# A change to a kernel

A Trainium2 kernel in raw Bass. Each change is traced through the code before it is run; then its result is given, and at the end why.

## The inputs

From the reference program:

~~~python
kernel_name = 'mk_seq_preln_d1_jaxref_r8_47c918'
_drawn_inputs = setup_inputs
def setup_inputs(seed: int=0):
    np.random.seed(seed)
    _w = jnp.asarray
    def _L0_attn_setup():
        import jax, jax.numpy as jnp
        import numpy as np
        import math
        N_HEADS = 16
        def rotate_half(x):
            x1 = x[..., :x.shape[-1] // 2]
            x2 = x[..., x.shape[-1] // 2:]
            return jnp.concatenate([-x2, x1], axis=-1)
        key = jax.random.key(seed)
        ks = jax.random.split(key, 3)
        B, S, D = (2, 256, 256)
        x = jax.random.normal(ks[0], (B, S, D), dtype=jnp.float32)
        w_qkv = jax.random.normal(ks[1], (D, 3 * D), dtype=jnp.float32) * (1.0 / math.sqrt(D))
        b_qkv = jnp.zeros((3 * D,), dtype=jnp.float32)
        w_o = jax.random.normal(ks[2], (D, D), dtype=jnp.float32) * (1.0 / math.sqrt(D))
        b_o = jnp.zeros((D,), dtype=jnp.float32)
        return {'x': x, 'w_qkv': w_qkv, 'b_qkv': b_qkv, 'w_o': w_o, 'b_o': b_o}
    _L0_attn_in = _L0_attn_setup()
    def _L0_ffn_setup():
        import jax, jax.numpy as jnp
        import numpy as np
        B, S, D_IN, D_OUT = (4, 256, 256, 256)
        EPS = 1e-10
        key = jax.random.key(seed)
        kx, kw, kb = jax.random.split(key, 3)
        x = jax.random.normal(kx, (B, S, D_IN), dtype=jnp.float32)
        weight = jax.random.normal(kw, (D_OUT, D_IN), dtype=jnp.float32) * 0.02
        bias = jax.random.normal(kb, (D_OUT,), dtype=jnp.float32) * 0.02
        return {'x': x, 'weight': weight, 'bias': bias}
    _L0_ffn_in = _L0_ffn_setup()
    _d = {'L0_attn_x': _L0_attn_in['x'], 'L0_attn_w_qkv': _L0_attn_in['w_qkv'], 'L0_attn_b_qkv': _L0_attn_in['b_qkv'], 'L0_attn_w_o': _L0_attn_in['w_o'], 'L0_attn_b_o': _L0_attn_in['b_o'], 'L0_ffn_weight': _L0_ffn_in['weight'], 'L0_ffn_bias': _L0_ffn_in['bias']}
    _x0 = _d['L0_attn_x']
    _d['L0_attn_x'] = jax.random.normal(jax.random.fold_in(jax.random.key(seed), 1), (8, 256, 256), dtype=_x0.dtype)
    del _x0
    return _d
def setup_inputs(seed=0):
    import zlib
    import numpy as np
    out = dict(_drawn_inputs(seed))
    spreads = {'L0_attn_b_qkv': (0.0, 0.1), 'L0_attn_b_o': (0.0, 0.1)}
    factors = {'L0_ffn_bias': 2.938}
    for name, (base, spread) in spreads.items():
        noise = np.random.default_rng([zlib.crc32(name.encode()), seed]).standard_normal(out[name].shape)
        drawn = base * np.exp(spread * noise) if base else spread * noise
        out[name] = jnp.asarray(drawn.astype(out[name].dtype))
    for name, factor in factors.items():
        out[name] = (out[name] * factor).astype(out[name].dtype)
    return out
~~~

## The kernel

This version passes the check below. Parts that the changes do not touch are left out, as marked.

~~~python
from contextlib import ExitStack
import numpy as np
import concourse.bass as bass
from concourse import mybir
F32 = mybir.dt.float32
F32R = mybir.dt.float32r
BF16 = mybir.dt.bfloat16
ALU = mybir.AluOpType
ACT = mybir.ActivationFunctionType
AX = mybir.AxisListType
P = 128
B, S, D = 8, 256, 256
H, HD = 16, 16
T = S // P
C = D // P
HALF = HD // 2
QK = 2 * D
ROWS = 64
PROD = 3 * HD
PAIRS = H // 2
G = H // 4
VW = 32
FILLS = 3 * G
EPS = 1e-5
TERNARY_EPS = 1e-10
MASKED = -9e15
# ... lines 27 to 32 stand in the diff
    def number(self):
        return self.pair * 2 + self.c
    def count(self, per, n):
        least = per * self.c + n
        if isinstance(self.pair, int):
            return least
        assert least > 0
        return self.pair * (2 * per) + least
    def slot_count(self, per, n):
        least = per * (self.c // 2) + n
        if isinstance(self.pair, int):
            return least
        assert least > 0
        return self.pair * per + least
def wait(eng, sem, value):
    if not isinstance(value, int) or value > 0:
        eng.wait_ge(sem, value)
# ... lines 50 to 58 left out
def layer_kernel(nc, x, w_qkv, b_qkv, w_o, b_o, w_f, b_f, consts, out):
    ctx = ExitStack()
    with ctx:
        def sb(name, shape, dt=F32):
            return ctx.enter_context(nc.sbuf_tensor(name, shape, dt))
        def sem(name):
            return ctx.enter_context(nc.semaphore(name))
        const = sb("const", [P, C_END])
        tab = const[:, C_TAB:C_ID].rearrange("p (t n) -> p t n", t=T)
        ident = const[:, C_ID:C_MASK]
# ... lines 69 to 71 left out
        wqk_h = sb("wqk_h", [P, C, QK], F32R)
        wqk_l = sb("wqk_l", [P, C, QK], F32R)
        wv_h = sb("wv_h", [P, C, D], F32R)
        wv_l = sb("wv_l", [P, C, D], F32R)
        wo = sb("wo", [P, C, D])
# ... lines 77 to 79 left out
        wf_t = sb("wf_t", [P, C, D])
# ... lines 81 to 83 left out
        bias = sb("bias", [2, 5 * D])
        bias_h = sb("bias_h", [2, 5 * D])
        bias_l = sb("bias_l", [2, 5 * D])
# ... lines 87 to 93 stand in the diff
        minus_half = sb("minus_half", [P, T])
        xn = sb("xn", [P, T, D])
        xn_h = sb("xn_h", [P, C, S], F32R)
        xn_l = sb("xn_l", [P, C, S], F32R)
# ... lines 98 to 100 left out
        q_parts = sb("q_parts", [P, T, H, ROWS], F32R)
        k_parts = sb("k_parts", [P, T, H, ROWS], F32R)
# ... lines 103 to 107 left out
        max_t = sb("max_t", [2 * H, S])
        probs = [sb(f"probs{i}", [P, FILLS // 2, 512]) for i in range(2)]
        o_t = [sb(f"o_t{i}", [P, 2, 512]) for i in range(2)]
        rsum = sb("rsum", [P, T, H])
        attn = sb("attn", [P, T, H, HD])
        attn_t = sb("attn_t", [P, C, S])
        x2 = sb("x2", [P, T, D])
        stats2 = sb("stats2", [P, T, 6])
        mean_var2 = sb("mean_var2", [P, T, 2])
# ... lines 117 to 123 stand in the diff
        scoret_ps = [bank(f"scoret_ps{i}") for i in range(2)]
        pv_ps = bank("pv_ps")
        a0_ps = bank("a0_ps")
        a1_ps = bank("a1_ps")
        c_ps = bank("c_ps")
        consts_in, wqkv_in, w_in, bias_in = (sem(n) for n in ("consts_in", "wqkv_in", "w_in", "bias_in"))
        x_in = [sem(f"x_in{i}") for i in range(3)]
        memsets = sem("memsets")
        dve_passed, pool_passed = sem("dve_passed"), sem("pool_passed")
        masks_made = sem("masks_made")
        wh_made, wl_made = sem("wh_made"), sem("wl_made")
        bias_h_made, bias_made = sem("bias_h_made"), sem("bias_made")
        wf_step, wf_sum_ps, wf_ready, wft_ps, wft_made = (
            sem(n) for n in ("wf_step", "wf_sum_ps", "wf_ready", "wft_ps", "wft_made"))
        stats_step = sem("stats_step")
        var_made = sem("var_made")
        rstd_step, rstd_made = sem("rstd_step"), sem("rstd_made")
        xn_made = sem("xn_made")
        xnt_ps = sem("xnt_ps")
        xnh_made, xnl_made = sem("xnh_made"), sem("xnl_made")
        qk_ps, v_ps = sem("qk_ps"), sem("v_ps")
        rope_mul = sem("rope_mul")
        rope_made = sem("rope_made")
# ... lines 147 to 153 stand in the diff
        maxt_ps, maxt_made = sem("maxt_ps"), sem("maxt_made")
        max_rows = [sem(f"max_rows{i}") for i in range(2)]
        scoret_done = sem("scoret_done")
        exp_done = sem("exp_done")
        causal_done = sem("causal_done")
        pv_done = sem("pv_done")
        o_made = sem("o_made")
        ot_ps = sem("ot_ps")
        rsum_made, attn_made = sem("rsum_made"), sem("attn_made")
        attnt_ps, attnt_made = sem("attnt_ps"), sem("attnt_made")
        proj_ps, x2_made = sem("proj_ps"), sem("x2_made")
        stats2_step, var2_made = sem("stats2_step"), sem("var2_made")
        rstd2_step, rstd2_made = sem("rstd2_step"), sem("rstd2_made")
        xn2_made, xn2t_ps, xn2t_made = sem("xn2_made"), sem("xn2t_ps"), sem("xn2t_made")
        ffn_ps, y_made = sem("ffn_ps"), sem("y_made")
# ... lines 169 to 181 stand in the diff
        def scoret_fill(n):
# ... lines 183 to 189 stand in the diff
            sp.dma_start(xs[:, 0], x[0].rearrange("(t p) d -> p t d", p=P)).then_inc(x_in[0], 16)
            sp.dma_start(const[:], consts).then_inc(consts_in, 16)
            sp.dma_start(wqkv[:], w_qkv.rearrange("(c p) n -> p c n", p=P)).then_inc(wqkv_in, 16)
            for part, b, n in ((0, b_qkv, 3 * D), (3 * D, b_o, D), (4 * D, b_f, D)):
                for r in range(2):
                    sp.dma_start(bias[r:r + 1, part:part + n], b.rearrange("(a n) -> a n", a=1)).then_inc(bias_in, 16)
            sp.dma_start(xs[:, 1], x[1].rearrange("(t p) d -> p t d", p=P)).then_inc(x_in[1], 16)
            sp.dma_start(wo[:], w_o.rearrange("(c p) n -> p c n", p=P)).then_inc(w_in, 16)
# ... lines 198 to 204 stand in the diff
                        for r in range(2):
                            row = ROWS * r + PROD + part
                            src = part * H + r * PAIRS
                            sp.dma_start(q_t[b.slot][row:row + 1, :, :].bitcast(F32),
                                         max_t[src:src + PAIRS, :]).then_inc(max_rows[b.slot], 16)
# ... lines 210 to 221 stand in the diff
                nc.gpsimd.memset(v[i][:, :, :, HD:VW], 1.0).then_inc(memsets, 1)
            nc.gpsimd.memset(q_parts[:, :, :, PROD:ROWS].bitcast(F32), 0.0).then_inc(memsets, 1)
            nc.gpsimd.memset(k_parts[:, :, :, PROD:PROD + 2].bitcast(F32), 1.0).then_inc(memsets, 1)
            nc.gpsimd.memset(k_parts[:, :, :, PROD + 2:ROWS].bitcast(F32), 0.0).then_inc(memsets, 1)
            def inverse_deviation(dst, mv, var_sem, step_sem, made_sem, s):
                wait_apart(pool, var_sem, s.count(1, 1), pool_passed)
                nc.gpsimd.tensor_scalar(dst[:, 0], mv[:, :, 1], 1.0, EPS, ALU.mult, ALU.add).then_inc(step_sem, 1)
                wait(pool, step_sem, s.count(1, 1))
                nc.gpsimd.tensor_tensor(dst[:, 1], dst[:, 0], minus_half[:], ALU.pow).then_inc(made_sem, 1)
            def rope_sum(a, t):
                wait(pool, rope_mul, a.count(2, t + 1))
                wait(pool, low_made, a.count(2, t - 1))
                for half in range(2):
                    dst = roped[:, t, :, :, half * HALF:(half + 1) * HALF].rearrange("p h w i -> p (h w) i")
                    cos = rope_c[:, t, half * D:(half + 1) * D].rearrange("p (n i) -> p n i", i=HALF)
                    sin = rope_s[:, t, half * D:(half + 1) * D].rearrange("p (n i) -> p n i", i=HALF)
                    last = nc.gpsimd.tensor_tensor(dst, cos, sin, ALU.add)
                    if half == 0:
                        last.then_inc(rope_made, 1)
                last.then_inc(rope_made, 1)
            def low_parts(a, t):
                wait(pool, high_made, a.count(2, t + 1))
                nc.gpsimd.tensor_tensor(q_parts[:, t, :, HD:2 * HD], roped[:, t, :, 0, :],
# ... lines 245 to 276 stand in the diff
            act.wait_ge(wqkv_in, 16)
            for c in range(C):
                w = wqkv[:, c, :].rearrange("p (h w s i) -> p h w s i", h=H, w=3, s=2)
                for s in range(2):
                    dst = wqk_h[:, c, s * D:(s + 1) * D].rearrange("p (h w i) -> p h w i", h=H, w=2)
                    nc.scalar.copy(dst, w[:, :, 0:2, s, :]).then_inc(wh_made, 1)
                nc.scalar.copy(wv_h[:, c, :].rearrange("p (h d) -> p h d", h=H),
                               wqkv[:, c, :].rearrange("p (h n) -> p h n", h=H)[:, :, 2 * HD:]).then_inc(wh_made, 1)
            act.wait_ge(bias_in, 16 * 6)
            nc.scalar.copy(bias_hr[:], bias[:]).then_inc(bias_h_made, 1)
            def max_t_copy(b):
                wait(act, maxt_ps, b.count(1, 1))
# ... lines 289 to 295 stand in the diff
                nc.scalar.copy(q_parts[:, t].rearrange("p h (r d) -> p h r d", r=4)[:, :, 0:3:2, :],
                               spread(roped[:, t, :, 0, :], 2, 2))
                nc.scalar.copy(k_parts[:, t, :, 0:2 * HD].rearrange("p h (r d) -> p h r d", r=2),
                               spread(roped[:, t, :, 1, :], 2, 2)).then_inc(high_made, 1)
# ... lines 300 to 349 stand in the diff
            def normalise(dst, src, mv, rs, made):
                for t in range(T):
                    last = nc.vector.tensor_scalar(dst[:, t], src[t], mv[:, t, 0:1], rs[:, 1, t:t + 1],
                                                   ALU.subtract, ALU.mult)
                last.then_inc(made, 1)
            def statistics(s, st, mv, src, step, made):
                for t in range(T):
                    nc.vector.bn_stats(st[:, t], src[t]).then_inc(step, 1)
                for t in range(T):
                    wait_apart(dve, step, s.count(T, t + 1), dve_passed)
                    last = nc.vector.bn_aggr(mv[:, t], st[:, t])
                last.then_inc(made, 1)
            def x_tiles(a):
                return [xs[:, a.number(), t, :] for t in range(T)]
# ... lines 364 to 425 left out
            def rope_products(a, t):
# ... lines 427 to 433 left out
                for half in range(2):
                    other = 1 - half
                    last = nc.vector.tensor_tensor(
                        rope_s[:, t, half * D:(half + 1) * D].rearrange("p (n i) -> p n i", i=HD),
                        src[:, other * D:(other + 1) * D].rearrange("p (n i) -> p n i", i=HD),
                        spread(tab[:, t, TAB_SIN + half * HD:TAB_SIN + (half + 1) * HD], 1, n // 2), ALU.mult)
# ... lines 440 to 451 stand in the diff
                                            score_ps[r][:].rearrange("p (h k) -> p h k", k=keys),
                                            AX.X, ALU.max, negate=True).then_inc(max_done, 1)
            def split_maxima(b):
                view = neg_max[:].rearrange("p t r u -> p t (r u)")
                dst = max_parts
                wait(dve, max_done, b.count(FILLS, FILLS))
                wait(dve, maxt_ps, b.count(1, 0))
                nc.vector.tensor_copy(dst[:, :, 0], view).then_inc(maxh_made, 1)
                wait(dve, maxh_made, b.count(1, 1))
                nc.vector.tensor_tensor(dst[:, :, 1], view, dst[:, :, 0].bitcast(F32), ALU.subtract).then_inc(max_split, 1)
            def o_copy(b, half):
                wait(dve, pv_done, b.count(G, 2 * half + 2))
# ... lines 464 to 529 stand in the diff
            mm = nc.tensor.matmul
            def transposed(dst, src, sig, value=1):
                for c in range(C):
                    for t in range(T):
                        last = nc.tensor.transpose(dst[:, c * S + t * P:c * S + (t + 1) * P],
                                                   src[:, t, c * P:(c + 1) * P], ident)
# ... lines 536 to 542 stand in the diff
                transposed(c_ps, wf_up, wft_ps)
            def project(a, dst, wh, wl, cols, bias_from, t, sig):
                n = cols.stop - cols.start
                mm(dst[:, cols], ones_r[:], bias_rows[:, bias_from:bias_from + n], start=True, stop=False)
                for c in range(C):
                    toks = slice(t * P, (t + 1) * P)
                    for xpart, wpart in ((xn_h, wh), (xn_h, wl), (xn_l, wh)):
                        last = mm(dst[:, cols], xpart[:, c, toks], wpart[:, c, :], start=False,
# ... lines 551 to 595 stand in the diff
                    mm(diagonal, ident_bf[:], mask_bf[:, 0:len(pairs), :], start=True, stop=False,
                       skip_group_check=True)
                    rows = slice(ROWS * r, ROWS * r + PROD)
                    for i, u in enumerate(pairs):
                        last = mm(dst[:, i * keys:(i + 1) * keys], q_t[a.slot][rows, u, t * P:(t + 1) * P],
                                  k_t[a.slot][rows, u, 0:keys], start=False, stop=u == pairs[-1],
                                  skip_group_check=True)
# ... lines 603 to 617 stand in the diff
                    rows = slice(ROWS * r, ROWS * (r + 1))
                    for i, u in enumerate(pairs):
                        last = mm(scoret_ps[r][:, i * width:(i + 1) * width],
                                  k_t[b.slot][rows, u, t * P:(t + 1) * P],
# ... lines 622 to 631 stand in the diff
                    for i in range(4):
                        u, r = i // 2, i % 2
                        if t == 0:
                            src = pr[:, 4 * e + r, u * S:(u + 1) * S]
                        else:
                            src = pr[:, 2 + r, (2 * e + u) * P:(2 * e + u + 1) * P]
                        last = mm(pv_ps[VW * i:VW * (i + 1), base + t * P:base + S], v[b.slot][:, t, 4 * g + i, :],
                                  src, start=t == 0, stop=t == 1)
                last.then_inc(pv_done, 1)
# ... lines 641 to 651 stand in the diff
                for t in range(T):
                    cols = slice(t * D, (t + 1) * D)
                    mm(c_ps[:, cols], ones_r[:], bias_rows[:, bias_from:bias_from + D], start=True, stop=False)
                    for c in range(C):
# ... lines 656 to 712 stand in the diff
    freq = np.arange(S, dtype=np.float32)[:, None] * inv_freq.astype(np.float32)[None, :]
    for_x, for_rotated = np.sin(freq), np.cos(freq)
# ... lines 715 to 729 left out
def kernel(**inputs):
# ... lines 731 to 735 left out
    args = [nc.dram_tensor(name, a.shape, mybir.dt.from_np(a.dtype), kind="ExternalInput").ap()
            for name, a in arrays.items()]
    args.append(nc.dram_tensor("out_y", (B, S, D), F32, kind="ExternalOutput").ap())
# ... lines 739 to 741 left out
~~~

## The check

Each version is built for the chip and then run in the instruction-level simulator with its race detector on. The run must end, and the outputs must be finite and agree with the reference within bounds. A version can fail by a data race, a semaphore race, a deadlock, NaN or inf, wrong values, a read of memory that it has not written, or a refusal by the build. The simulator fills memory that was never written with NaN and refuses most reads of bytes that still belong to an earlier tile. The race detector takes semaphore waits and drains, with what follows from them, as order. Queue order serves between TensorE's matmuls and transposes, except in the row-tile case below; on another engine it does not order a compute instruction's write after an earlier compute instruction's read, whatever the distance. It also counts as data races, when nothing orders them, two engines on one PSUM bank and 32-partition quadrant, reads included; two matmuls from different row tiles of one tiling mode into one bank and quadrant; and two Pool instructions in which different Q7 cores both read or both write the same 16 partitions, the cores being counted from each operand's start partition. A wait on an engine's compute instruction covers its earlier compute instructions. Most reads of SBUF or PSUM bytes last written under another tensor's name are refused, padding included.

## Change 1, to the kernel above

~~~diff
--- before.py
+++ after.py
@@ -27,6 +27,9 @@
 TAB_COS, TAB_SIN = 0, HD
 TAB = HD + 2 * HD
 C_TAB, C_ID, C_MASK, C_SEL, C_END = 0, T * TAB, T * TAB + P, T * TAB + 2 * P, T * TAB + 2 * P + 2
+def do(seq, step, *args):
+    if seq:
+        step(seq, *args)
 class Seq:
     def __init__(self, c, pair=0):
         self.c, self.pair, self.slot = c, pair, c % 2
@@ -87,7 +90,7 @@
         bias_hr = sb("bias_hr", [2, 5 * D], F32R)
         bias_rows = sb("bias_rows", [2, 5 * D], F32R)
         ones_r = sb("ones_r", [2, P], F32R)
-        xs = sb("xs", [P, B, T, D])
+        xs = sb("xs", [P, B + 1, T, D])
         stats = sb("stats", [P, T, 6])
         mean_var = sb("mean_var", [P, T, 2])
         rstd = sb("rstd", [P, 2, T])
@@ -117,7 +120,6 @@
         rstd2 = sb("rstd2", [P, 2, T])
         xn2 = sb("xn2", [P, T, D])
         xn2_t = sb("xn2_t", [P, C, S])
-        y = sb("y", [P, B, T, D])
         def bank(name):
             return ctx.enter_context(nc.psum_tensor(name, [P, 512], F32))
         score_ps = [bank(f"score_ps{i}") for i in range(2)]
@@ -147,7 +149,7 @@
         high_made, low_made = sem("high_made"), sem("low_made")
         v_made = sem("v_made")
         qkt_ps = sem("qkt_ps")
-        qkt_even, qkt_odd = sem("qkt_even"), sem("qkt_odd")
+        qkt_act, qkt_dve = sem("qkt_act"), sem("qkt_dve")
         score_done = sem("score_done")
         max_done = sem("max_done")
         maxh_made, max_split = sem("maxh_made"), sem("max_split")
@@ -169,13 +171,14 @@
         y_out = sem("y_out")
         LOOPS = (B - 2) // 2
         def turns(eng, turn):
-            turn(Seq(0), None, None)
-            turn(Seq(1), Seq(0), None)
+            turn(Seq(0), None, None, None)
+            turn(Seq(1), Seq(0), None, None)
+            turn(Seq(2), Seq(1), Seq(0), None)
             with eng.Fori(0, LOOPS) as pair:
                 for u in range(2):
-                    turn(Seq(2 + u, pair), Seq(1 + u, pair), Seq(u, pair))
-            turn(None, Seq(B - 1), Seq(B - 2))
-            turn(None, None, Seq(B - 1))
+                    turn(Seq(3 + u, pair), Seq(2 + u, pair), Seq(1 + u, pair), Seq(u, pair))
+            turn(None, None, Seq(B - 1), Seq(B - 2))
+            turn(None, None, None, Seq(B - 1))
         def score_fill(n):
             r, m = n % 2, n // 2
             return (r, 0, range(4 * m, 4 * m + 4), P) if m < 2 else (r, 1, range(2 * m - 4, 2 * m - 2), S)
@@ -183,7 +186,17 @@
             r, octet, m = n % 2, n // (FILLS // 2), n % (FILLS // 2) // 2
             first = 4 * octet
             return r, m % 2, (range(first, first + 2), range(first, first + 4), range(first + 2, first + 4))[m]
-        GROUP_FILLS = [range(0, 4), range(4, 6), range(6, 10), range(10, FILLS)]
+        GROUP_FILLS = (4, 6, 10, FILLS)
+        qkt_banks = [a0_ps, a1_ps, *score_ps]
+        QKT_ACT = (0, 2, 3, 4, 6, 7)
+        QKT_DVE = (1, 5)
+        ot_banks = [c_ps, pv_ps]
+        def wait_qkt_evacuated(eng, s, n):
+            copied, mine = (qkt_act, QKT_ACT) if n in QKT_ACT else (qkt_dve, QKT_DVE)
+            wait(eng, copied, s.count(len(mine), mine.index(n) + 1))
+        def wait_qkt_of_last(eng, s, n):
+            copied, mine = (qkt_act, QKT_ACT) if n in QKT_ACT else (qkt_dve, QKT_DVE)
+            wait(eng, copied, s.count(len(mine), mine.index(n) + 1 - len(mine)))
         block = ctx.enter_context(nc.Block())
         @block.sync
         def _(sp):
@@ -198,7 +211,7 @@
             sp.dma_start(wf[:], w_f.rearrange("(c p) n -> p c n", p=P)).then_inc(w_in, 16)
             for n in range(2, B):
                 sp.dma_start(xs[:, n], x[n].rearrange("(t p) d -> p t d", p=P)).then_inc(x_in[2], 16)
-            def turn(a, b, c):
+            def turn(z, a, b, c):
                 if b:
                     wait(sp, maxt_made, b.count(1, 1))
                     for part in range(2):
@@ -210,12 +223,13 @@
                 if c:
                     wait(sp, y_made, c.count(1, 1))
                     sp.dma_start(out[c.number()].rearrange("(t p) d -> p t d", p=P),
-                                 y[:, c.number()]).then_inc(y_out, 16)
+                                 xs[:, c.number()]).then_inc(y_out, 16)
             turns(sp, turn)
             sp.wait_ge(y_out, 16 * B)
         @block.gpsimd
         def _(pool):
             nc.gpsimd.memset(minus_half[:], -0.5).then_inc(memsets, 1)
+            nc.gpsimd.memset(xs[:, B], 0.0).then_inc(memsets, 1)
             nc.gpsimd.memset(ones[:], 1.0).then_inc(memsets, 1)
             nc.gpsimd.memset(ones_r[:].bitcast(F32), 1.0).then_inc(memsets, 1)
             for i in range(2):
@@ -245,32 +259,31 @@
                                         q_parts[:, t, :, 0:HD].bitcast(F32), ALU.subtract)
                 nc.gpsimd.tensor_tensor(k_parts[:, t, :, 2 * HD:PROD], roped[:, t, :, 1, :],
                                         k_parts[:, t, :, 0:HD].bitcast(F32), ALU.subtract).then_inc(low_made, 1)
-            def causal(b, g):
-                for n in GROUP_FILLS[g]:
+            def causal(b, m):
+                for n in (2 * m, 2 * m + 1):
                     wait_apart(pool, exp_done, b.count(FILLS, n + 1), pool_passed)
                     _, _, pairs = scoret_fill(n)
-                    blk = probs[g // 2][:, n % 6, :].rearrange("p (h q) -> p h q", h=len(pairs))[:, :, 0:P]
+                    blk = probs[n // 6][:, n % 6, :].rearrange("p (h q) -> p h q", h=len(pairs))[:, :, 0:P]
                     nc.gpsimd.affine_select(out=blk, in_=blk, compare_op=ALU.is_ge, fill=0.0, base=0,
                                             pattern=[[0, blk.shape[1]], [1, P]],
                                             channel_multiplier=-1).then_inc(causal_done, 1)
-            def turn(a, b, c):
-                if a:
-                    inverse_deviation(rstd, mean_var, var_made, rstd_step, rstd_made, a)
-                    rope_sum(a, 0)
-                    rope_sum(a, 1)
-                    low_parts(a, 0)
-                    low_parts(a, 1)
-                if b:
-                    causal(b, 0)
-                    causal(b, 1)
-                    if not c:
-                        causal(b, 2)
-                        causal(b, 3)
-                if c:
-                    inverse_deviation(rstd2, mean_var2, var2_made, rstd2_step, rstd2_made, c)
-                if b and c:
-                    causal(b, 2)
-                    causal(b, 3)
+            def deviation(z):
+                inverse_deviation(rstd, mean_var, var_made, rstd_step, rstd_made, z)
+            def deviation2(c):
+                inverse_deviation(rstd2, mean_var2, var2_made, rstd2_step, rstd2_made, c)
+            def turn(z, a, b, c):
+                do(a, rope_sum, 0)
+                do(a, rope_sum, 1)
+                do(b, causal, 0)
+                do(a, low_parts, 0)
+                do(a, low_parts, 1)
+                do(b, causal, 1)
+                do(c, deviation2)
+                do(b, causal, 2)
+                do(z, deviation)
+                do(b, causal, 3)
+                do(b, causal, 4)
+                do(b, causal, 5)
             turns(pool, turn)
         @block.scalar
         def _(act):
@@ -289,7 +302,7 @@
                 if b.c >= 1 or not isinstance(b.pair, int):
                     before = Seq(b.c - 1, b.pair)
                     wait(act, max_rows[before.slot], before.slot_count(64, 64))
-                nc.scalar.copy(max_t[:], a1_ps[0:2 * H, 0:S]).then_inc(maxt_made, 1)
+                nc.scalar.copy(max_t[:], pv_ps[0:2 * H, 0:S]).then_inc(maxt_made, 1)
             def high_parts(a, t):
                 wait(act, rope_made, a.count(4, 2 * t + 2))
                 wait(act, qkt_ps, a.count(8, 0))
@@ -300,50 +313,51 @@
             def qkt_copy(a, n):
                 wait(act, qkt_ps, a.count(8, n + 1))
                 dst = (q_t if n < 4 else k_t)[a.slot]
-                src = a0_ps if n % 2 == 0 else a1_ps
                 nc.scalar.copy(dst[:, 2 * (n % 4):2 * (n % 4) + 2, :].rearrange("p u s -> p (u s)"),
-                               src[:]).then_inc(qkt_even if n % 2 == 0 else qkt_odd, 1)
-            def exps(b, g):
-                wait(act, pv_done, b.count(G, g - g % 2 - 2))
-                for n in GROUP_FILLS[g]:
+                               qkt_banks[n % 4][:]).then_inc(qkt_act, 1)
+            def exps(b, m):
+                if m % 3 == 0:
+                    wait(act, pv_done, b.count(G, 2 * (m // 3) - 2))
+                for n in (2 * m, 2 * m + 1):
                     wait(act, scoret_done, b.count(FILLS, n + 1))
-                    nc.scalar.activation(probs[g // 2][:, n % 6, :], scoret_ps[n % 2][:], ACT.Exp).then_inc(exp_done, 1)
-            def turn(a, b, c):
-                if b:
-                    max_t_copy(b)
-                if a:
-                    wait(act, xnt_ps, a.count(1, 1))
-                    wait(act, v_ps, a.count(1, 0))
-                    nc.scalar.copy(xn_h[:].rearrange("p c s -> p (c s)"), a0_ps[:]).then_inc(xnh_made, 1)
-                if a:
-                    wait(act, v_ps, a.count(1, 1))
-                    wait(act, pv_done, a.count(G, -G))
-                    nc.scalar.copy(v[a.slot][:, :, :, 0:HD].rearrange("p t h d -> p (t h) d"),
-                                   a1_ps[:].rearrange("p (n d) -> p n d", d=HD)).then_inc(v_made, 1)
-                if b:
-                    exps(b, 0)
-                if c:
-                    wait(act, attnt_ps, c.count(1, 1))
-                    nc.scalar.copy(attn_t[:].rearrange("p c s -> p (c s)"), c_ps[:]).then_inc(attnt_made, 1)
-                if a:
-                    high_parts(a, 0)
-                    high_parts(a, 1)
-                if b:
-                    exps(b, 1)
+                    nc.scalar.activation(probs[n // 6][:, n % 6, :], scoret_ps[n % 2][:], ACT.Exp).then_inc(exp_done, 1)
+            def xn_high(a):
+                wait(act, xnt_ps, a.count(1, 1))
+                wait(act, v_ps, a.count(1, 0))
+                nc.scalar.copy(xn_h[:].rearrange("p c s -> p (c s)"), a0_ps[:]).then_inc(xnh_made, 1)
+            def attn_t_copy(c):
+                wait(act, attnt_ps, c.count(1, 1))
+                nc.scalar.copy(attn_t[:].rearrange("p c s -> p (c s)"), c_ps[:]).then_inc(attnt_made, 1)
+            def v_copy(a):
+                wait(act, v_ps, a.count(1, 1))
+                wait(act, pv_done, a.count(G, -G))
+                nc.scalar.copy(v[a.slot][:, :, :, 0:HD].rearrange("p t h d -> p (t h) d"),
+                               a1_ps[:].rearrange("p (n d) -> p n d", d=HD)).then_inc(v_made, 1)
+            def xn2_t_copy(c):
+                wait(act, xn2t_ps, c.count(1, 1))
+                nc.scalar.copy(xn2_t[:].rearrange("p c s -> p (c s)"), c_ps[:]).then_inc(xn2t_made, 1)
+            def turn(z, a, b, c):
+                do(a, xn_high)
+                do(b, max_t_copy)
+                do(c, attn_t_copy)
+                do(a, high_parts, 0)
+                do(a, v_copy)
+                do(b, exps, 0)
+                do(a, high_parts, 1)
+                do(b, exps, 1)
                 if a:
                     wait(act, scoret_done, a.count(FILLS, -FILLS))
-                    for n in (0, 1, 3):
-                        qkt_copy(a, n)
-                if b:
-                    exps(b, 2)
-                if a:
-                    for n in (4, 6, 7):
-                        qkt_copy(a, n)
-                if c:
-                    wait(act, xn2t_ps, c.count(1, 1))
-                    nc.scalar.copy(xn2_t[:].rearrange("p c s -> p (c s)"), c_ps[:]).then_inc(xn2t_made, 1)
-                if b:
-                    exps(b, 3)
+                do(a, qkt_copy, 0)
+                do(b, exps, 2)
+                do(a, qkt_copy, 2)
+                do(a, qkt_copy, 3)
+                do(b, exps, 3)
+                do(a, qkt_copy, 4)
+                do(c, xn2_t_copy)
+                do(b, exps, 4)
+                do(a, qkt_copy, 6)
+                do(a, qkt_copy, 7)
+                do(b, exps, 5)
             turns(act, turn)
         @block.vector
         def _(dve):
@@ -440,12 +454,12 @@
                 last.then_inc(rope_mul, 1)
             def qkt_copy(a, n):
                 wait(dve, qkt_ps, a.count(8, n + 1))
+                wait(dve, scoret_done, a.count(FILLS, -FILLS))
                 dst = (q_t if n < 4 else k_t)[a.slot]
-                src = a0_ps if n % 2 == 0 else a1_ps
                 nc.vector.tensor_copy(dst[:, 2 * (n % 4):2 * (n % 4) + 2, :].rearrange("p u s -> p (u s)"),
-                                      src[:]).then_inc(qkt_even if n % 2 == 0 else qkt_odd, 1)
-            def maxima(a, fills):
-                for n in fills:
+                                      qkt_banks[n % 4][:]).then_inc(qkt_dve, 1)
+            def maxima(a, m):
+                for n in (2 * m, 2 * m + 1):
                     r, t, pairs, keys = score_fill(n)
                     wait(dve, score_done, a.count(FILLS, n + 1))
                     nc.vector.tensor_reduce(neg_max[:, t, r, pairs.start:pairs.stop],
@@ -464,66 +478,68 @@
                 nc.vector.tensor_copy(o_t[b.slot][:, half, :], pv_ps[:]).then_inc(o_made, 1)
             def normalise_attention(c, t):
                 wait(dve, ot_ps, c.count(2, t + 1))
-                heads = c_ps[:].rearrange("p (h n) -> p h n", h=H)
+                heads = ot_banks[t][:].rearrange("p (h n) -> p h n", h=H)
                 nc.vector.reciprocal(rsum[:, t], heads[:, :, HD]).then_inc(rsum_made, 1)
                 wait(dve, rsum_made, c.count(2, t + 1))
                 nc.vector.tensor_tensor(attn[:, t], heads[:, :, 0:HD], spread(rsum[:, t], 2, HD),
                                         ALU.mult).then_inc(attn_made, 1)
             prepare()
             ternary_sum()
-            def turn(a, b, c):
-                if b:
-                    split_maxima(b)
-                if a:
-                    if isinstance(a.pair, int):
-                        wait(dve, x_in[a.c], 16)
-                    else:
-                        dve.wait_ge(x_in[2], 16 * (B - 2))
-                    statistics(a, stats, mean_var, x_tiles(a), stats_step, var_made)
-                if c:
-                    normalise_attention(c, 0)
-                if a:
-                    wait(dve, rstd_made, a.count(1, 1))
-                    wait(dve, xnt_ps, a.count(1, 0))
-                    normalise(xn, x_tiles(a), mean_var, rstd, xn_made)
-                if c:
-                    normalise_attention(c, 1)
-                if a:
-                    wait(dve, xnh_made, a.count(1, 1))
-                    wait(dve, v_ps, a.count(1, 0))
-                    nc.vector.tensor_tensor(xn_l[:].rearrange("p c s -> p (c s)"), a0_ps[:],
-                                            xn_h[:].bitcast(F32).rearrange("p c s -> p (c s)"),
-                                            ALU.subtract).then_inc(xnl_made, 1)
-                    rope_products(a, 0)
-                    rope_products(a, 1)
-                if not c and a and not b:
+            def first_statistics(z):
+                if isinstance(z.pair, int) and z.c < 2:
+                    dve.wait_ge(x_in[z.c], 16)
+                else:
+                    dve.wait_ge(x_in[2], 16 * (B - 2))
+                    dve.wait_ge(memsets, 9)
+                statistics(z, stats, mean_var, x_tiles(z), stats_step, var_made)
+            def first_normalise(z):
+                wait(dve, rstd_made, z.count(1, 1))
+                wait(dve, xnt_ps, z.count(1, 0))
+                normalise(xn, x_tiles(z), mean_var, rstd, xn_made)
+            def xn_low(a):
+                wait(dve, xnh_made, a.count(1, 1))
+                wait(dve, v_ps, a.count(1, 0))
+                nc.vector.tensor_tensor(xn_l[:].rearrange("p c s -> p (c s)"), a0_ps[:],
+                                        xn_h[:].bitcast(F32).rearrange("p c s -> p (c s)"),
+                                        ALU.subtract).then_inc(xnl_made, 1)
+            def residual(c):
+                wait(dve, proj_ps, c.count(1, 1))
+                nc.vector.tensor_tensor(x2[:].rearrange("p t d -> p (t d)"), c_ps[:],
+                                        xs[:, c.number()].rearrange("p t d -> p (t d)"),
+                                        ALU.add).then_inc(x2_made, 1)
+                wait(dve, x2_made, c.count(1, 1))
+                statistics(c, stats2, mean_var2, [x2[:, t] for t in range(T)], stats2_step, var2_made)
+            def second_normalise(c):
+                wait(dve, rstd2_made, c.count(1, 1))
+                normalise(xn2, [x2[:, t] for t in range(T)], mean_var2, rstd2, xn2_made)
+            def output(c):
+                wait(dve, ffn_ps, c.count(1, 1))
+                nc.vector.tensor_tensor(xs[:, c.number()].rearrange("p t d -> p (t d)"), c_ps[:],
+                                        x2[:].rearrange("p t d -> p (t d)"), ALU.add).then_inc(y_made, 1)
+            def turn(z, a, b, c):
+                do(b, split_maxima)
+                do(c, normalise_attention, 0)
+                do(a, xn_low)
+                do(c, normalise_attention, 1)
+                do(a, rope_products, 0)
+                do(a, rope_products, 1)
+                if a and not b:
                     ternary_weights()
-                if c:
-                    wait(dve, proj_ps, c.count(1, 1))
-                    nc.vector.tensor_tensor(x2[:].rearrange("p t d -> p (t d)"), c_ps[:],
-                                            xs[:, c.number()].rearrange("p t d -> p (t d)"),
-                                            ALU.add).then_inc(x2_made, 1)
-                    wait(dve, x2_made, c.count(1, 1))
-                    statistics(c, stats2, mean_var2, [x2[:, t] for t in range(T)], stats2_step, var2_made)
-                if a:
-                    qkt_copy(a, 2)
-                if b:
-                    o_copy(b, 0)
-                if a:
-                    qkt_copy(a, 5)
-                if c:
-                    wait(dve, rstd2_made, c.count(1, 1))
-                    normalise(xn2, [x2[:, t] for t in range(T)], mean_var2, rstd2, xn2_made)
-                if a:
-                    maxima(a, range(8))
-                if c:
-                    wait(dve, ffn_ps, c.count(1, 1))
-                    nc.vector.tensor_tensor(y[:, c.number()].rearrange("p t d -> p (t d)"), c_ps[:],
-                                            x2[:].rearrange("p t d -> p (t d)"), ALU.add).then_inc(y_made, 1)
-                if b:
-                    o_copy(b, 1)
-                if a:
-                    maxima(a, range(8, FILLS))
+                do(c, residual)
+                do(a, qkt_copy, 1)
+                do(c, second_normalise)
+                do(z, first_statistics)
+                do(b, o_copy, 0)
+                do(a, qkt_copy, 5)
+                do(z, first_normalise)
+                do(a, maxima, 0)
+                do(a, maxima, 1)
+                do(a, maxima, 2)
+                do(c, output)
+                do(a, maxima, 3)
+                do(b, o_copy, 1)
+                do(a, maxima, 4)
+                do(a, maxima, 5)
             turns(dve, turn)
         @block.tensor
         def _(pe):
@@ -536,7 +552,7 @@
                 last.then_inc(sig, value)
             def ternary_scale():
                 pe.wait_ge(wf_step, 1)
-                pe.wait_ge(memsets, 8)
+                pe.wait_ge(memsets, 9)
                 mm(c_ps[:, 0:1], ones[:], wf_abs[:, 0:1], start=True, stop=True).then_inc(wf_sum_ps, 1)
             def ternary_transpose():
                 pe.wait_ge(wf_ready, 1)
@@ -551,45 +567,49 @@
                                   stop=c == C - 1 and xpart is xn_l)
                 if sig is not None:
                     last.then_inc(sig, 1)
-            def qkv(a):
-                if isinstance(a.pair, int) and a.c == 0:
-                    pe.wait_ge(bias_made, 7)
-                    pe.wait_ge(wl_made, 6)
-                    pe.wait_ge(memsets, 8)
-                wait(pe, xnh_made, a.count(1, 1))
-                wait(pe, xnl_made, a.count(1, 1))
-                wait(pe, maxt_made, a.count(1, 0))
-                wait(pe, qkt_odd, a.count(4, 0))
-                project(a, a1_ps, wqk_h, wqk_l, slice(0, QK), 0, 0, qk_ps)
-                project(a, a0_ps, wqk_h, wqk_l, slice(0, QK), 0, 1, qk_ps)
+            def xn_transpose(a):
+                wait(pe, xn_made, a.count(1, 1))
+                wait_qkt_of_last(pe, a, 4)
+                transposed(a0_ps, xn, xnt_ps)
+            def qk_project(a, t):
+                if t == 0:
+                    if isinstance(a.pair, int) and a.c == 0:
+                        pe.wait_ge(bias_made, 7)
+                        pe.wait_ge(wl_made, 6)
+                        pe.wait_ge(memsets, 9)
+                    wait(pe, xnh_made, a.count(1, 1))
+                    wait(pe, xnl_made, a.count(1, 1))
+                    wait_qkt_of_last(pe, a, 5)
+                project(a, a1_ps if t == 0 else a0_ps, wqk_h, wqk_l, slice(0, QK), 0, t, qk_ps)
+            def v_project(a):
                 wait(pe, rope_mul, a.count(2, 1))
                 project(a, a1_ps, wv_h, wv_l, slice(0, D), QK, 0, None)
                 project(a, a1_ps, wv_h, wv_l, slice(D, 2 * D), QK, 1, v_ps)
-            def qk_transpose(a, banks):
-                for n in banks:
-                    if n == 0:
-                        wait(pe, low_made, a.count(2, 2))
-                        wait(pe, rope_mul, a.count(2, 2))
-                    if n == 1:
-                        wait(pe, v_made, a.count(1, 1))
-                    if n >= 2:
-                        wait(pe, qkt_even if n % 2 == 0 else qkt_odd, a.count(4, n // 2))
-                    dst = a0_ps if n % 2 == 0 else a1_ps
-                    for i in range(2):
-                        u = 2 * (n % 4) + i
-                        for t in range(T):
-                            parts = (q_parts if n < 4 else k_parts)[:, t, 2 * u:2 * u + 2, :]
-                            src = parts.bitcast(F32).rearrange("p h n -> p (h n)")
-                            last = nc.tensor.transpose(dst[:, i * S + t * P:i * S + (t + 1) * P], src, ident)
-                    last.then_inc(qkt_ps, 1)
-            def scores(a, fills):
-                for n in fills:
+            def qk_transpose(a, n):
+                if n == 0:
+                    wait(pe, low_made, a.count(2, 2))
+                    wait(pe, rope_mul, a.count(2, 2))
+                if n == 1:
+                    wait(pe, v_made, a.count(1, 1))
+                if n == 2:
+                    wait(pe, max_done, a.count(FILLS, 0))
+                if n >= 4:
+                    wait_qkt_evacuated(pe, a, n - 4)
+                for i in range(2):
+                    u = 2 * (n % 4) + i
+                    for t in range(T):
+                        parts = (q_parts if n < 4 else k_parts)[:, t, 2 * u:2 * u + 2, :]
+                        src = parts.bitcast(F32).rearrange("p h n -> p (h n)")
+                        last = nc.tensor.transpose(qkt_banks[n % 4][:, i * S + t * P:i * S + (t + 1) * P], src, ident)
+                last.then_inc(qkt_ps, 1)
+            def scores(a, m):
+                if m == 0:
+                    wait_qkt_evacuated(pe, a, 7)
+                    wait_qkt_evacuated(pe, a, 5)
+                    if isinstance(a.pair, int) and a.c == 0:
+                        pe.wait_ge(masks_made, 2)
+                for n in (2 * m, 2 * m + 1):
                     r, t, pairs, keys = score_fill(n)
-                    if n == 0:
-                        wait(pe, qkt_even, a.count(4, 4))
-                        wait(pe, qkt_odd, a.count(4, 4))
-                        if isinstance(a.pair, int) and a.c == 0:
-                            pe.wait_ge(masks_made, 2)
                     wait(pe, max_done, a.count(FILLS, n - 1))
                     dst = score_ps[r]
                     diagonal = dst[:].rearrange("p (h k) -> p h k", k=keys)[:, :, keys - P:keys]
@@ -603,15 +623,16 @@
                     last.then_inc(score_done, 1)
             def maxima_transpose(b):
                 wait(pe, max_split, b.count(1, 1))
-                wait(pe, qkt_odd, b.count(4, 4))
+                if b.c > 0:
+                    wait(pe, attn_made, b.count(2, 0))
                 for t in range(T):
-                    last = nc.tensor.transpose(a1_ps[0:2 * H, t * P:(t + 1) * P],
+                    last = nc.tensor.transpose(pv_ps[0:2 * H, t * P:(t + 1) * P],
                                                max_parts[:, t].bitcast(F32).rearrange("p w h -> p (w h)"), ident)
                 last.then_inc(maxt_ps, 1)
-            def scores_t(b, g):
-                if g == 0:
+            def scores_t(b, m):
+                if m == 0:
                     wait(pe, max_rows[b.slot], b.slot_count(64, 64))
-                for n in GROUP_FILLS[g]:
+                for n in (2 * m, 2 * m + 1):
                     wait(pe, exp_done, b.count(FILLS, n - 1))
                     r, t, pairs = scoret_fill(n)
                     width = S - t * P
@@ -622,10 +643,12 @@
                                   q_t[b.slot][rows, u, t * P:S], start=True, stop=True)
                     last.then_inc(scoret_done, 1)
             def values(b, g):
-                wait(pe, causal_done, b.count(FILLS, GROUP_FILLS[g].stop))
+                wait(pe, causal_done, b.count(FILLS, GROUP_FILLS[g]))
                 wait(pe, v_made, b.count(1, 1))
-                if g % 2 == 0:
-                    wait(pe, o_made, b.count(2, g // 2))
+                if g == 0:
+                    wait(pe, maxt_made, b.count(1, 1))
+                if g == 2:
+                    wait(pe, o_made, b.count(2, 1))
                 pr, e = probs[g // 2], g % 2
                 base = (g % 2) * S
                 for t in range(T):
@@ -641,11 +664,9 @@
             def o_transpose(c):
                 wait(pe, o_made, c.count(2, 2))
                 for t in range(T):
-                    if t == 1:
-                        wait(pe, attn_made, c.count(2, 1))
                     for g in range(G):
                         last = nc.tensor.transpose(
-                            c_ps[:, g * P:(g + 1) * P],
+                            ot_banks[t][:, g * P:(g + 1) * P],
                             o_t[c.slot][:, g // 2, (g % 2) * S + t * P:(g % 2) * S + (t + 1) * P], ident)
                     last.then_inc(ot_ps, 1)
             def linear(src_t, w, bias_from, sig):
@@ -656,57 +677,58 @@
                         last = mm(c_ps[:, cols], src_t[:, c, t * P:(t + 1) * P], w[:, c, :], start=False, stop=c == C - 1)
                 last.then_inc(sig, 1)
             pe.wait_ge(consts_in, 16)
-            def turn(a, b, c):
+            def attn_transpose(c):
+                wait(pe, attn_made, c.count(2, 2))
+                transposed(c_ps, attn[:].rearrange("p t h d -> p t (h d)"), attnt_ps)
+            def attn_project(c):
+                wait(pe, attnt_made, c.count(1, 1))
+                linear(attn_t, wo, 3 * D, proj_ps)
+            def xn2_transpose(c):
+                wait(pe, xn2_made, c.count(1, 1))
+                transposed(c_ps, xn2, xn2t_ps)
+            def ternary_linear(c):
+                wait(pe, xn2t_made, c.count(1, 1))
+                linear(xn2_t, wf_t, 4 * D, ffn_ps)
+            def turn(z, a, b, c):
                 first = a and not b
-                if c:
-                    o_transpose(c)
-                if b:
-                    maxima_transpose(b)
-                if a:
-                    wait(pe, xn_made, a.count(1, 1))
-                    wait(pe, qkt_even, a.count(4, 0))
-                    transposed(a0_ps, xn, xnt_ps)
-                    qkv(a)
+                do(c, o_transpose)
+                do(a, xn_transpose)
+                do(a, qk_project, 0)
+                do(b, maxima_transpose)
+                do(c, attn_transpose)
+                do(a, qk_project, 1)
+                do(a, v_project)
                 if first:
                     ternary_scale()
-                if b:
-                    scores_t(b, 0)
-                if c:
-                    wait(pe, attn_made, c.count(2, 2))
-                    transposed(c_ps, attn[:].rearrange("p t h d -> p t (h d)"), attnt_ps)
-                if b:
-                    scores_t(b, 1)
-                    values(b, 0)
-                if a:
-                    qk_transpose(a, range(0, 4))
-                if c:
-                    wait(pe, attnt_made, c.count(1, 1))
-                    linear(attn_t, wo, 3 * D, proj_ps)
-                if b:
-                    scores_t(b, 2)
-                    values(b, 1)
+                do(b, scores_t, 0)
+                do(c, attn_project)
+                do(b, scores_t, 1)
+                do(b, values, 0)
+                do(a, qk_transpose, 0)
+                do(a, qk_transpose, 1)
+                do(b, scores_t, 2)
                 if first:
                     ternary_transpose()
-                if a:
-                    qk_transpose(a, range(4, 8))
-                if c:
-                    wait(pe, xn2_made, c.count(1, 1))
-                    transposed(c_ps, xn2, xn2t_ps)
-                if b:
-                    scores_t(b, 3)
-                if a:
-                    scores(a, range(0, 4))
-                if b:
-                    values(b, 2)
-                if a:
-                    scores(a, range(4, 8))
-                if c:
-                    wait(pe, xn2t_made, c.count(1, 1))
-                    linear(xn2_t, wf_t, 4 * D, ffn_ps)
-                if b:
-                    values(b, 3)
-                if a:
-                    scores(a, range(8, FILLS))
+                do(a, qk_transpose, 2)
+                do(a, qk_transpose, 3)
+                do(b, values, 1)
+                do(b, scores_t, 3)
+                do(a, qk_transpose, 4)
+                do(a, qk_transpose, 5)
+                do(c, xn2_transpose)
+                do(b, scores_t, 4)
+                do(a, qk_transpose, 6)
+                do(a, qk_transpose, 7)
+                do(b, values, 2)
+                do(a, scores, 0)
+                do(b, scores_t, 5)
+                do(a, scores, 1)
+                do(c, ternary_linear)
+                do(a, scores, 2)
+                do(b, values, 3)
+                do(a, scores, 3)
+                do(a, scores, 4)
+                do(a, scores, 5)
             turns(pe, turn)
 def constants():
     inv_freq = (np.float32(1.0) / np.float32(10000.0) ** (np.arange(0, HD, 2, dtype=np.float32) / np.float32(HD)))
~~~

### Trace

1. Hunks in order.
 - `do` helper. `xs` gains a ninth slab; `y` is removed. `qkt_even/odd` become `qkt_act/qkt_dve`.
 - `turns` gains stage `z` (statistics of the next sequence) and an extra first turn.
 - `GROUP_FILLS` becomes end counts. `qkt_banks` = a0, a1, score0, score1. `ot_banks` = c_ps, pv_ps. Two evacuation wait helpers are added.
 - SP stores from `xs`. Pool adds memset `xs[:, B]` and works per fill pair.
 - ACT copies qkt 0,2,3,4,6,7, and `max_t` comes from `pv_ps`. DVE copies 1 and 5, `output` writes `xs`, and its order changes.
 - PE has finer steps, `maxima_transpose` into `pv_ps`, and o transposes into two banks.

2. Which sequences run? LOOPS = 3. z: 0,1,2, then 3..8. a: 0,1, then 2..7. b: 0, then 1..6, then 7. c: 0..5 in the loop, then 6, 7. The largest index is z = 2*2+4 = 8, inside B+1 = 9 slabs; `out` sees c at most 5 in the loop. Slab 8 is zeroed by Pool, and `dve.wait_ge(memsets, 9)` precedes its read. The variance is 0, so (0+1e-5)^-0.5 is finite, and its xn is never transposed. Space shrinks: y gives back 16 KiB and xs takes 2.

3. Does `count` with a register hit `assert least > 0`? Smallest c values in the loop: z 3, a 2, b 1, c 0. `pv_done b.count(G, -2)` = 2; `attn_made b.count(2, 0)` = 2; `exp_done` with n=0: 11; `wait_qkt_of_last(a,4)` = 12-2 = 10; a's `count(FILLS,-FILLS)` = 12. Every c count has n ≥ 1. None trips.

4. Memset count: minus_half, xs, ones, ones_r, v twice, q_parts, k_parts twice = 9, matching all three waits of 9 shown. `prepare` is left out, so an intermediate wait there cannot be read.

5. Writing the result over the input: `output(c)` writes `xs[c]`. Its earlier readers are bn_stats, `normalise` and `residual`, all DVE, so queue order does not serve. The statistics reads are waited through `stats_step`; normalise goes xn_made → PE → xnt_ps → ACT → `xnh_made`, waited in `xn_low`; residual is closed by DVE's own `wait(dve, x2_made, ...)`. SP reads after y_made, and nothing rewrites the slab.

6. Could statistics(z) overwrite mean_var too early? Normalise(z-1) read it in the previous turn. `xn_low(a)` with a = z-1 waits xnh_made before `first_statistics(z)`. Pool's read precedes rstd_made, which DVE waited. `stats` closes by the same wait. Pool rewrites rstd only after var_made(z), later on DVE than the old normalise. xn is guarded by `wait(dve, xnt_ps, z.count(1, 0))`.

7. Banks a0 and a1. xn_transpose(a) needs qkt 4 of a-1 copied: index 3 of 6 gives 6a-2 = 6(a-1)+4, correct. qk_project(a,0) into a1 needs copy 5: 2a+2-2 = 2a, correct. ACT and DVE both read a0, but `xn_low` waits `xnh_made`. qk_project(a,1) follows the xnh/xnl waits made at t == 0. v_project waits rope_mul 2a+1; transpose 0 waits rope_mul 2a+2; transpose 1 waits v_made.

8. Score banks now hold transposes 2,3,6,7. Transpose 2 waits `max_done` 12a, so all old maxima reads are done; transpose 3 follows it. Transposes 6 and 7 wait act copies of 2 and 3 (6a+2, 6a+3). Scores wait 6a+6 and qkt_dve 2a+2, so both banks are evacuated and q_t/k_t complete. Moving from full-array transposes to row tiles is therefore covered by a completed copy, not by queue order. Written bits: the mask matmul with start=True clears the bank in all four quadrants, and the following matmuls overwrite or add as intended.

9. pv_ps has three uses per turn. o_transpose(c), t=1, waits o_made 2c+2, the last DVE read of it. DVE reads it in normalise_attention(c,1). maxima_transpose(b) waits attn_made 2b = 2(c+1), both halves; b = 0 has no predecessor. ACT copies partitions 0..31, and `values(b,0)` waits maxt_made. values(b,2) waits o_made 2b+1. In each quadrant t=0 starts and t=1 adds before the next start, so clearing harms no open group. All 128 partitions and 512 columns are written before `o_copy`.

10. c_ps: o_transpose(c) no longer has a wait at t=1, but that half is now in pv_ps. Its t=0 half follows output(c-1), because o_copy(c,1) comes after output on DVE. attn_transpose waits attn_made 2c+2; the project, xn2 transpose and final linear each wait on the copy or residual before them.

11. q_t reuse: both copiers wait scoret_done 12(a-1), which covers scores_t(a-2); those had waited its max_rows DMAs. The removed qkt_odd wait in maxima_transpose: max_split follows all maxima, which follow scores that waited both copy counts, so the max-row DMAs still land after every copy.

12. probs: exps m=0 waits 4b-2, m=3 waits 4b, freeing each half. Fill n goes to probs[n//6] on both ACT and Pool. values wait 4, 6, 10, 12 causal fills, as the old ends. x2: output(c) reads it and residual(c+1) rewrites it; in between DVE waits max_done after its own later maxima, and in the last turn ot_ps via o_made after o_copy(7,1).

13. Deadlock, turn 0: stats(0), Pool deviation(0), normalise(0); PE and ACT are idle. Turn 1: PE transposes, projects and runs ternary_scale; DVE ternary_weights needs only PE work up to ternary_transpose, which precedes transposes 2..7 and needs v_made and low_made from ACT and Pool, independent of later DVE work.

14. Middle turn z=4,a=3,b=2,c=1. PE o, xn, qk0 need split_maxima, normalise 0 and xn_low: available. maxima_transpose needs normalise 1. v_project needs rope product 0. ACT goes high0, v, exps0, high1, exps1; Pool causal0, low0, low1, causal1 matches. values(b,0) needs causal1, after exps1 and scores_t 1. values(b,1) needs causal2 behind deviation2, whose residual needs only attn_project, already issued. DVE o_copy 0 then follows values 1; stats(z) precedes it, so Pool deviation(z) can pass before causal3. scores_t 3 needs exps2; scores_t 4 exps3; values 2 causal4 and o_copy 0; scores(a,0) copies 7 and 5. DVE maxima 2 needs scores 2, output needs the linear before it, maxima 3 needs scores 3 after values 3, whose causal5 depends on ACT alone. No cycle.

15. Last turns: z and a are None. maxima_transpose(7) waits attn_made 14, met by c = 6. o_transpose(7) waits o_made 16, met. y_out reaches 128.

16. No fault is found. The riskiest access is maxima_transpose into pv_ps, closed by `wait(pe, attn_made, b.count(2, 0))` before it and the maxt_made wait after it. What remains open is `wait_apart`, the left-out part of `rope_products`, and any memset wait in `prepare`. The forecast is a pass.

Verdict before the run: it passes the check (chance of passing: 86 in 100).

### Result

The version passed the check.

## Why change 1 passed

A near version deadlocked:

~~~text
DeadlockException: Deadlock detected!
simulate(): machine quiescent with 13 timeline(s) still parked — deadlock:
  Core 0: ACT waits for PE, PE waits for DVE, DVE waits for ACT.
  The program has branches, so an instruction said to be still to come may never run.
  Core 0: ACT is stuck at I-535 (RegisterAlu, just before kernel.py:326): xnt_ps (Sem125) is 2 and must be >= 3. PE I-1754 (Matmult, kernel.py:549) would add 1, but comes 9 instructions after I-1737, where PE is stuck; 1 more instruction would add to it.
[cut]
~~~

From that version to this one:

~~~diff
--- before.py
+++ after.py
@@ -191,4 +191,5 @@
         QKT_ACT = (0, 2, 3, 4, 6, 7)
         QKT_DVE = (1, 5)
+        ot_banks = [c_ps, pv_ps]
         def wait_qkt_evacuated(eng, s, n):
             copied, mine = (qkt_act, QKT_ACT) if n in QKT_ACT else (qkt_dve, QKT_DVE)
@@ -478,5 +479,5 @@
             def normalise_attention(c, t):
                 wait(dve, ot_ps, c.count(2, t + 1))
-                heads = c_ps[:].rearrange("p (h n) -> p h n", h=H)
+                heads = ot_banks[t][:].rearrange("p (h n) -> p h n", h=H)
                 nc.vector.reciprocal(rsum[:, t], heads[:, :, HD]).then_inc(rsum_made, 1)
                 wait(dve, rsum_made, c.count(2, t + 1))
@@ -518,6 +519,6 @@
             def turn(z, a, b, c):
                 do(b, split_maxima)
+                do(c, normalise_attention, 0)
                 do(a, xn_low)
-                do(c, normalise_attention, 0)
                 do(c, normalise_attention, 1)
                 do(a, rope_products, 0)
@@ -623,5 +624,6 @@
             def maxima_transpose(b):
                 wait(pe, max_split, b.count(1, 1))
-                wait(pe, o_made, b.count(2, 0))
+                if b.c > 0:
+                    wait(pe, attn_made, b.count(2, 0))
                 for t in range(T):
                     last = nc.tensor.transpose(pv_ps[0:2 * H, t * P:(t + 1) * P],
@@ -663,9 +665,7 @@
                 wait(pe, o_made, c.count(2, 2))
                 for t in range(T):
-                    if t == 1:
-                        wait(pe, attn_made, c.count(2, 1))
                     for g in range(G):
                         last = nc.tensor.transpose(
-                            c_ps[:, g * P:(g + 1) * P],
+                            ot_banks[t][:, g * P:(g + 1) * P],
                             o_t[c.slot][:, g // 2, (g % 2) * S + t * P:(g % 2) * S + (t + 1) * P], ident)
                     last.then_inc(ot_ps, 1)
~~~

The easiest place to break is the start of a steady turn, where PE queues `do(c, o_transpose)` before `do(a, xn_transpose)`. In the near version the second half of `o_transpose(c)` waited for `attn_made` from `normalise_attention(c, 0)`. DVE had queued that behind `xn_low(a)`, which waits for `xnh_made`. ACT makes `xnh_made` only after `xnt_ps`, and PE makes `xnt_ps` in the queued `xn_transpose(a)`. The message shows this at the first turn with a `c`: ACT needs `xnt_ps` 3 (a = 2) and it is 2, PE waits for DVE, DVE waits for ACT. That I-1737 is the `t == 1` wait is likely; the message does not name it.

This version cuts the ring twice. `ot_banks[t]` puts the second half in `pv_ps`, so PE no longer waits there. DVE also runs `normalise_attention, 0` before `xn_low`. By the code, either edit alone breaks that ring; neither was run alone.

The second bank must then be protected from `maxima_transpose(b)`, which writes `pv_ps` in the same turn. `wait(pe, attn_made, b.count(2, 0))` holds it until both halves are read: 2b = 2(c+1). `o_transpose` itself waits for `o_made` 2c+2, after the last `o_copy` read. The rule is from the code: a queue runs in order, so a wait blocks everything behind it.

On a chip. No chip run of this version is shown, and a pass in the simulator leaves that open.

The trace in hindsight. Steps 9, 10 and 14 decided it: bank reuse and the turn without a cycle.

Step 14 errs twice. "PE o, xn, qk0 need split_maxima, normalise 0 and xn_low" is wrong for the first two: `o_transpose` waits only for `o_made`, and `xn_transpose` for `xn_made` and a `qkt_act` count, all from the previous turn. That independence is what keeps the ring open. "whose causal5 depends on ACT alone" is also wrong: Pool queues it behind `deviation(z)`, which needs DVE's `first_statistics(z)`, itself earlier than `maxima`, so no cycle follows.

The other counts recompute as stated. The pass settles, for the check, the doubts on `wait_apart`, the unseen part of `rope_products` and `prepare`, which step 16 left open.

To carry over. When steps of a software pipeline are reordered across engine queues, follow each wait in the middle of a step to its producer and list what that producer is queued behind. If a second PSUM bank removes such a wait, check that the bank's next writer waits for its new reader.
